# A change to a kernel

A Trainium2 kernel in raw Bass. Each change is traced through the code before it is run; then its result is given, and at the end why.

## The inputs

The reference program's inputs, by name, type and shape:

~~~text
x: float32 [6250, 128]
src: int32 [200000]
dst: int32 [200000]
edge_weight: float32 [200000]
L0_gnn_weight: float32 [3, 128, 128]
L0_gnn_w_ih: float32 [384, 128]
L0_gnn_w_hh: float32 [384, 128]
L0_gnn_b_ih: float32 [384]
L0_gnn_b_hh: float32 [384]
L1_gnn_W0: float32 [128, 128]
L1_gnn_b0: float32 [128]
L1_gnn_W1: float32 [128, 128]
L1_gnn_b1: float32 [128]
L1_gnn_W2: float32 [128, 128]
L1_gnn_b2: float32 [128]
~~~

## The kernel

This version passes the check below. Parts that the changes do not touch are left out, as marked.

~~~python
from contextlib import ExitStack
import concourse.bass as bass
from concourse import mybir
F32 = mybir.dt.float32
I32 = mybir.dt.int32
I16 = mybir.dt.int16
F16 = mybir.dt.float16
BF16 = mybir.dt.bfloat16
ALU = mybir.AluOpType
ACT = mybir.ActivationFunctionType
P = 128
N_NODES = 6250
# ... lines 13 to 22 left out
TILES = -(-N_NODES // P)
NODES = TILES * P
FULL = N_NODES // P
TAIL = N_NODES - FULL * P
GROUPS = 14
GW = NODES // GROUPS
# ... lines 29 to 39 left out
ROW_BUFS = 10
# ... lines 41 to 43 left out
RUNS = len(RUN_LENGTHS)
REST = RUN_PAIRS - (RUNS - 1) * P
assert 2 * REST == P
ROUNDS = sum(RUN_LENGTHS)
# ... lines 48 to 51 left out
WIN = 2
SLOTS = P
SHARE = SLOTS // WIN
OWN = SHARE - 1
LANES = 112
# ... lines 57 to 66 left out
BUFS = 2
UNIT = 4
UNITS = BATCH // UNIT
WPARTS = 3
KINDS = 1 + WPARTS
SPAN = WIN * LANES
STRIP_BATCHES = SUB // WIN // BATCH
STRIPS_PER_GATHER = SPAN // SUB
BATCHES = STRIPS_PER_GATHER * STRIP_BATCHES
# ... lines 76 to 78 left out
PT = TILES // PAIRS
# ... lines 80 to 84 left out
CHUNK = 4
CHUNKS = [(c, min(CHUNK, TILES - c)) for c in range(0, TILES, CHUNK)]
NC = len(CHUNKS)
SECOND_BANKS = [1, 2, 3, 5] * 3 + [1]
THIRD_BANKS = [6, 7, 6, 7, 0, 6, 7, 0, 6, 7, 6, 7, 6]
def gnn_program(nc, x, src, dst, firsts, nodes, edges, edge_weight, gnn_w, w_ih, w_hh, b_ih, b_hh,
                W0, b0, W1, b1, W2, b2, out):
    ctx = ExitStack()
    with ctx:
        def sb(name, shape, dt=F32):
            return ctx.enter_context(nc.sbuf_tensor(name, shape, dt))
        def sem(name):
            return ctx.enter_context(nc.semaphore(name))
# ... lines 98 to 100 left out
        x_keep = nc.dram_tensor("x_keep", [P, NODES], F32).ap()
# ... lines 102 to 108 left out
        xT = sb("xT", [P, NODES])
# ... lines 110 to 113 left out
        Y = sb("Y", [P, TILES, P])
        ring_flat = sb("ring", [P, (WIN * STRIPS_PER_GATHER + 1) * ROW])[:, :]
        ident = sb("ident", [P, P])
# ... lines 117 to 157 left out
        take_now = sb("take_now", [LANES, WIN], I32)
# ... lines 159 to 166 left out
        own_row = sb("own_row", [LANES, WIN, GATHERS], I32)
        own_key = sb("own_key", [LANES, WIN, GATHERS + 1])
        own_lo = sb("own_lo", [LANES, WIN, GATHERS + 1])
# ... lines 170 to 191 left out
        src_r, dst_r = fallback(0, I32), fallback(1, I32)
        w_r, same, both, junk = (fallback(i) for i in range(2, 6))
        tjunk = fallback(6, F32, STRIPS - 1)
        ps = ctx.enter_context(nc.psum_tensor("ps", [P, 8, 512], F32))
# ... lines 196 to 201 stand in the diff
        s_bv = sem("s_bv")
        s_scw = sem("s_scw")
        s_scc = sem("s_scc")
        s_scattered = sem("s_scattered")
        s_slab = [sem(f"s_slab{s}") for s in range(SLABS)]
        s_used = sem("s_used")
        s_setp = sem("s_setp")
        s_warm = sem("s_warm")
        s_pad = sem("s_pad")
        s_xt = sem("s_xt")
# ... lines 212 to 220 left out
        s_keep = sem("s_keep")
# ... lines 222 to 251 left out
        s_leap = sem("s_leap")
# ... lines 253 to 255 left out
        s_take = sem("s_take")
        s_wsrc = sem("s_wsrc")
        s_own = sem("s_own")
        s_key = sem("s_key")
# ... lines 260 to 273 left out
        s_cola = sem("s_cola")
        s_colv = sem("s_colv")
# ... lines 276 to 302 left out
        s_act = sem("s_act")
        s_mark_dve = sem("s_mark_dve")
        s_mark_pool = sem("s_mark_pool")
        s_mark_pe = sem("s_mark_pe")
# ... lines 307 to 313 stand in the diff
        INDEX_STEPS = 3
        OWN_TILES = 4
        COL_STEPS = 2 * WPARTS
        HOT = 2 + WPARTS
# ... lines 318 to 323 stand in the diff
        START = 1
        FREE = 2
        SC = 8
        SC_FIRST = 11
# ... lines 328 to 336 left out
        def y_base(l, per_first):
            return per_first + NC * (l - 1) if l else 0
# ... lines 339 to 349 left out
        y_flat = Y[:, :, :].rearrange("p t f -> p (t f)")
        ROWS = 3
        widths = [ROWS * LANES, 2 * (2 + WPARTS) * LANES, 5 * SLOTS, 2 * 3 * SLOTS, BUFS * BATCH * P // 2,
# ... lines 353 to 355 left out
        transposed, columns, stages, edges_now, hot_lo, hot, near, run_nodes = (shared[:, starts_at[i]:starts_at[i + 1]] for i in range(8))
        transposed = transposed.rearrange("p (k w) -> p k w", k=ROWS)
        columns = columns.bitcast(BF16).rearrange("p (b k w t) -> p b k w t", b=2, k=2 + WPARTS, t=2)
# ... lines 359 to 383 left out
        def stage(i, dt=F32):
            v = stages[0:LANES, i * SLOTS:(i + 1) * SLOTS]
            return v if dt == F32 else v.bitcast(dt)
        key_now, lo_now, int_now, hits, weights_now = range(5)
        def weights_of(par):
            return edges_now[:, par, :, 1:2].rearrange("p e o -> p (e o)")
        def nodes_of(par, d):
            return edges_now[:, par, d * SHARE:d * SHARE + OWN, 2:3].bitcast(I16)[:, :, 0:1].rearrange("p e o -> p (e o)")
# ... lines 392 to 395 left out
        AGG_BANK, COLUMN_BANK, RZ_BANK, IH_BANK = 4, 5, 6, 7
# ... lines 397 to 410 left out
        def tile_cols(t, n=1):
            return slice(t * P, (t + n) * P)
        block = ctx.enter_context(nc.Block())
        @block.sync
# ... lines 415 to 428 stand in the diff
                        n = (first + l) * GROUPS + g
                        for s, (h0, h1) in enumerate(SLAB_TILES):
                            sp.wait_ge(s_used, SLABS * n + s + 1)
# ... lines 432 to 448 left out
            def store_strips(i, weighted):
                for par in range(2):
                    for b in range(STRIPS_PER_GATHER):
# ... lines 452 to 459 left out
                        else:
                            sp.sem_inc(s_sw[STRIPS_PER_GATHER * par + b], 16)
# ... lines 462 to 465 left out
            def spans_done():
# ... lines 467 to 470 left out
                sp.wait_ge(s_bmm, UNITS * (BUFS + BATCHES * GATHERS))
                sp.wait_ge(s_hot, HOT * BATCHES * GATHERS)
                sp.wait_ge(s_colp, GATHERS + 1)
                sp.wait_ge(s_wsrc, 16 * WIN * (GATHERS + 2))
                for buf in range(2):
                    sp.wait_ge(s_near[buf], 16 * ((GATHERS + 4 - buf) // 2))
                sp.wait_ge(s_colv, COL_STEPS * (GATHERS + 1))
                sp.wait_ge(s_keep, 16)
# ... lines 479 to 481 left out
            with sp.If(fits):
# ... lines 483 to 495 left out
                sp.dma_start(resT, x_keep).then_inc(s_kept, 16)
# ... lines 497 to 528 left out
                sp.dma_start(out[FULL * P:N_NODES, :], res_tile(FULL)[0:TAIL, :]).then_inc(s_out, 16)
                sp.wait_ge(s_out, 16 * (PAIRS + 2))
            with sp.Else():
                spans_done()
                sp.wait_ge(s_fgv, START + GV * GATHERS)
                sp.dma_start(xT[:, :], x_keep).then_inc(s_kept, 16)
# ... lines 535 to 549 left out
                sp.wait_ge(s_keep, 16)
                sp.dma_start(resT, x_keep).then_inc(s_kept, 16)
                layer_streams(adj_w, 0, N_LAYERS)
                layer_streams(adj_c, N_LAYERS, N_LAYERS)
                for j, (c, n) in enumerate(CHUNKS):
# ... lines 555 to 558 left out
                    else:
                        sp.dma_start(out[FULL * P:N_NODES, :], out_buf[0:TAIL, FULL, :]).then_inc(s_out, 16)
                sp.wait_ge(s_out, 16 * NC)
        @block.gpsimd
        def _(pool):
# ... lines 564 to 571 left out
            pool.memset(ident[:, :], 0.0).then_inc(s_const, 1)
            pool.memset(earlier[:, :], 1.0).then_inc(s_const, 1)
            pool.wait_ge(s_const, 2)
            pool.affine_select(out=ident[:, :], in_=ident[:, :], compare_op=ALU.not_equal, fill=1.0,
# ... lines 576 to 593 left out
            pool.iota(own_i[:, :, :], pattern=[[1, WIN], [WIN * LANES, GATHERS]], base=0, channel_multiplier=WIN)\
                .then_inc(s_const, 1)
            pool.memset(own_key[:, :, GATHERS:GATHERS + 1], 0.0).then_inc(s_const, 1)
            pool.memset(own_lo[:, :, GATHERS:GATHERS + 1], 0.0).then_inc(s_const, 1)
            def add_own(t, par):
                pool.tensor_copy(stage(weights_now), weights_of(par)).then_inc(s_own, 1)
# ... lines 600 to 606 stand in the diff
                    ins.then_inc(s_index, 1)
                    pool.wait_ge(s_index, INDEX_STEPS * g + made[0])
                    pool.sem_inc(s_mark_pool, 1)
                pool.wait_ge(s_leap, g + 1)
# ... lines 611 to 616 stand in the diff
                pool.indirect_dma_start(out=near[:, buf, :], out_offset=None,
                                        in_=nodes.rearrange("(e o) -> e o", o=1),
                                        in_offset=bass.IndirectOffsetOnAxis(ap=leap_i[:, buf:buf + 1], axis=0))\
                    .then_inc(s_near[buf], 16)
            def take_places(g, buf):
                pool.wait_ge(s_steps, WIN * (g + 1))
                pool.sem_inc(s_mark_pool, 1)
                pool.tensor_scalar(take_now[:, :], steps_in[:, :], leap_start[:, buf:buf + 1], float(N_EDGES - OWN),
                                   ALU.add, ALU.min).then_inc(s_take, 1)
                pool.wait_ge(s_take, g + 1)
                pool.sem_inc(s_mark_pool, 1)
            def gather(par, d):
                pool.indirect_dma_start(out=edges_now[:, par, d * SHARE:d * SHARE + OWN, :].bitcast(I32)
                                        .rearrange("p e k -> p (e k)"), out_offset=None, in_=edges,
                                        in_offset=bass.IndirectOffsetOnAxis(ap=take_now[:, d:d + 1], axis=0))\
                    .then_inc(s_wsrc, 16)
            def make_columns(t, par):
                made = [0]
                def col_step(ins):
                    made[0] += 1
                    ins.then_inc(s_colv, 1)
                    pool.wait_ge(s_colv, COL_STEPS * t + made[0])
                    pool.sem_inc(s_mark_pool, 1)
                pool.wait_ge(s_cola, t + 1)
                pool.sem_inc(s_mark_pool, 1)
                def twice(v):
                    return v.rearrange("p k (w o) -> p k w o", o=1)
                rest = transposed[:, 2:3, :]
                col_step(pool.tensor_copy(columns[:, par, 0:2, :, :],
                                          twice(transposed[:, 0:2, :]).to_broadcast([P, 2, LANES, 2])))
                for p in range(WPARTS):
                    part = columns[:, par, 2 + p:3 + p, :, :]
                    col_step(pool.tensor_copy(part, twice(rest).to_broadcast([P, 1, LANES, 2])))
                    if p < WPARTS - 1:
                        col_step(pool.tensor_tensor(twice(rest), twice(rest), part[:, :, :, 0:1], ALU.subtract))
                assert made[0] == COL_STEPS
            for par in range(2):
# ... lines 654 to 673 stand in the diff
                    pool.wait_ge(s_key, OWN_TILES + KEY_STEPS * (t + 2))
                    pool.wait_ge(s_colp, t + 1)
                    pool.sem_inc(s_mark_pool, 1)
                    add_own(t + 1, 1 - par)
                    take_places(t + 2, par)
                    if isinstance(t, int) and 0 <= t + 2 - (GATHERS - RUN_SPANS) < RUN_SPANS:
# ... lines 680 to 683 left out
                    if isinstance(t, int) and t == GATHERS - 3:
                        pool.dma_start(takes.rearrange("(s p) -> p s", p=LANES), span_take, allow_slow_non_contiguous=True)\
                            .then_inc(s_shuf, 16)
                    if isinstance(t, int) and t == GATHERS - 2:
                        deal_takes()
                    if isinstance(t, int) and t == GATHERS - 1:
                        gather_runs()
                    for d, k in enumerate(FETCH_AT):
                        pool.wait_ge(s_bmm, UNITS * (BUFS + BATCHES * t + k))
                        pool.sem_inc(s_mark_pool, 1)
                        gather(par, d)
                    make_columns(t + 1, 1 - par)
                    near_rows(t + 3, 1 - par)
                    pool.wait_ge(s_bmm, UNITS * (BUFS + BATCHES * t + NEAR_AT))
                    pool.sem_inc(s_mark_pool, 1)
                    gather_near(1 - par)
# ... lines 700 to 722 left out
            for buf in range(2):
                pool.wait_ge(s_near[buf], 16 * ((GATHERS + 4 - buf) // 2))
# ... lines 725 to 748 left out
            with pool.Else():
                pool.wait_ge(s_zero, 16 * 2 * STRIPS)
                with pool.Fori(0, BLOCKS) as b:
                    pool.wait_ge(s_bv, START + BV * (b + 1))
                    pool.sem_inc(s_mark_pool, 1)
# ... lines 754 to 759 left out
                    pool.sem_inc(s_scattered, 1)
        @block.tensor
        def _(pe):
            pe.sem_inc(s_used, SLABS)
            pe.sem_inc(s_used_h, 2 * HALVES)
            pe.sem_inc(s_evac, FREE)
            pe.sem_inc(s_act, FREE)
            pe.sem_inc(s_gate, FREE)
            for s in (s_gv, s_rz, s_n, s_ye, s_ye1, s_bv, s_scattered, s_frz, s_fgv, s_fn, s_fev, s_fgate, s_norm0, s_norm1):
                pe.sem_inc(s, START)
            pe.sem_inc(s_bmm, UNITS * BUFS)
            pe.sem_inc(s_bev, EV * UNITS)
            for s in (*s_sw, *s_sh):
                pe.sem_inc(s, 16)
            pe.sem_inc(s_cent, AHEAD)
            pe.wait_ge(s_const, N_CONST)
            def node_major(layer, w):
                for j, (c, n) in enumerate(CHUNKS):
                    pe.wait_ge(s_ye, START + NC * layer + max(j - 1, 0))
                    for k in range(n):
                        to, xt = ps[:, 6 + j % 2, k * P:(k + 1) * P], xT[:, tile_cols(c + k)]
                        if w is None:
                            mm = pe.transpose(to, xt, ident[:, :])
                        else:
                            mm = pe.matmul(to, xt, w, start=True, stop=True)
                    mm.then_inc(s_yp, 1)
                pe.wait_ge(s_ye, START + NC * layer + NC)
                pe.sem_inc(s_mark_pe, 1)
            def node_chunks(layer, lo, hi, banks):
                for j in range(lo, hi):
                    c, n = CHUNKS[j]
                    users = [i for i in range(j) if banks[i] == banks[j]]
                    if users:
                        pe.wait_ge(s_ye, START + NC * (layer - 1) + users[-1] + 1)
# ... lines 794 to 797 left out
                    for k in range(n):
                        mm = pe.transpose(ps[:, banks[j], k * P:(k + 1) * P], xT[:, tile_cols(c + k)], ident[:, :])
                    mm.then_inc(s_yp, 1)
            def aggregate(n, bank, last=True, slabs=range(SLABS), chunks_of=None, chunks_in_bank=0,
                          skipped=0):
                pe.wait_ge(s_evac, n + 1)
                for s in slabs:
                    h0, h1 = SLAB_TILES[s]
                    pe.wait_ge(s_slab[s], 16 * (n - skipped + 1))
                    for h in range(h0, h1):
                        if chunks_of is not None and (h % CHUNK == 0 or h == h0):
                            pe.wait_ge(s_ye, START + NC * (chunks_of - 1) + max(h // CHUNK + 1, chunks_in_bank))
                        mm = pe.matmul(ps[:, bank, 0:GW], Y[:, h, :], slab(s)[:, :, h - h0, :],
                                       start=(h == 0), stop=(last and h == TILES - 1))
                    mm.then_inc(s_used, 1)
            def gates(n, par, g):
# ... lines 814 to 816 left out
                pe.wait_ge(s_gv, START + GV * (n - 1) + 2 if isinstance(n, int) else START + GV * n)
# ... lines 818 to 822 left out
            def gru_layers(first, layers):
                with pe.Fori(0, layers) as l:
# ... lines 825 to 828 left out
                    pe.sem_inc(s_mark_pe, 1)
# ... lines 830 to 839 left out
            def layer_norm(which):
# ... lines 841 to 848 left out
                for g in range(GROUPS):
                    pe.wait_ge(s_sq, which * GROUPS + g + 1)
                    mm = pe.matmul(ps[:, 2, 0:GW], row_averager[:, GROUPS - 1 - g:GROUPS - 1 - g + P], group(y_flat, g),
                                   start=(g == 0), stop=(g == GROUPS - 1))
                mm.then_inc(s_var, 1)
# ... lines 854 to 859 left out
            def flip_runs(layer, group):
# ... lines 861 to 864 left out
                for d in range(WIN):
                    for run in range(RUNS - 1):
                        lo, hi = max(run * P, q0), min((run + 1) * P, q0 + GW // WIN)
                        if lo < hi:
                            c = d * GW // WIN + lo - q0
                            mm = pe.matmul(ps[:, bank, c:c + hi - lo], run_sums[:, run, d, :], ident[:, lo - run * P:hi - run * P],
                                           start=True, stop=True)
                    if group == GROUPS - 1:
                        c = (d + 1) * GW // WIN - REST
                        for half in range(2):
                            lanes = slice(half * REST, (half + 1) * REST)
                            mm = pe.matmul(ps[:, bank, c:c + REST], run_sums[:, RUNS - 1, d, :], ident[:, lanes],
                                           start=(half == 0), stop=(half == 1))
                mm.then_inc(s_flipr, 1)
# ... lines 879 to 899 left out
            def last_gru_layer():
# ... lines 901 to 911 left out
                for i in range(DENSE // 2):
# ... lines 913 to 921 left out
                    if i < DENSE // 2 - 1:
                        aggregate(n0 + 2 * i + 2, 0, skipped=SKIPPED)
                        if i == 0:
                            pe.wait_ge(s_sc, 9)
                            pe.transpose(ps[:, 7, 0:P], w_row[:, :], ident[:, :]).then_inc(s_bnd, 1)
# ... lines 927 to 937 left out
            def flip_sums(p, banks):
# ... lines 939 to 947 left out
                for bank, (k0, k1) in zip(banks, PAIR_CHUNKS):
                    for k in range(k0, k1):
                        mm = pe.transpose(ps[:, bank, (k - k0) * P:(k - k0 + 1) * P], xT[:, tile_cols(PT * p + k)],
                                          ident[:, :])
                mm.then_inc(s_flip0, 1)
            def first_messages(lo, hi):
                for c in range(lo, hi):
                    p, part = divmod(c, 2)
# ... lines 956 to 969 left out
                    for k in range(k0, k1):
                        mm = pe.matmul(ps[:, bank, (k - k0) * P:(k - k0 + 1) * P], xT[:, tile_cols(PT * p + k)], wcur[:, :],
                                       start=True, stop=True)
                    mm.then_inc(s_yp1, 1)
            def messages(l):
                pe.wait_ge(s_norm0, START + TILES)
                for j, (c, n) in enumerate(CHUNKS):
# ... lines 977 to 979 left out
                    for k in range(n):
                        mm = pe.matmul(ps[:, 2 + j % 6, k * P:(k + 1) * P], xT[:, tile_cols(c + k)],
                                       wT[:, 2 * N_LAYERS + l, :], start=True, stop=True)
                    mm.then_inc(s_yp1, 1)
# ... lines 984 to 987 left out
            def halves_of_group(l, i, par, parts, fresh=False):
                for s in parts:
                    h0, h1 = HALF_TILES[s]
                    pe.wait_ge(s_slab_h[HALVES * par + s], 16 * (PAIRS * l + i + 1))
                    for h in range(h0, h1):
# ... lines 993 to 999 left out
                        for part in (Y_high, Y_low):
                            mm = pe.matmul(ps[:, par, 0:GW], part[:, h, :], counts_slab(par, s)[:, :, h - h0, :],
                                           start=(h == 0 and part is Y_high), stop=(h == TILES - 1 and part is Y_low))
                    mm.then_inc(s_used_h, 1)
# ... lines 1004 to 1006 left out
            def flip_out(p, c):
# ... lines 1008 to 1011 left out
                for k in range(k0, k1):
                    mm = pe.transpose(ps[:, 4 + c, (k - k0) * P:(k - k0 + 1) * P], xT[:, tile_cols(PT * p + k)], ident[:, :])
                mm.then_inc(s_flip1, 1)
# ... lines 1015 to 1046 left out
            def slots_to_partitions(t):
                pe.wait_ge(s_own, OWN_STEPS * (t + 1))
                for kind, v in enumerate((key_now, lo_now, weights_now)):
                    mm = pe.transpose(ps[:, COLUMN_BANK, kind * LANES:(kind + 1) * LANES], stage(v),
                                      ident[0:LANES, 0:LANES])
                mm.then_inc(s_colp, 1)
            def build_unit(n, buf, a):
                pe.wait_ge(s_bev, EV * (UNITS * n + a + 1))
                for w in range(a * UNIT, (a + 1) * UNIT):
                    for part in range(WPARTS):
                        for d in range(WIN):
                            slots = slice(d * SHARE, (d + 1) * SHARE)
                            sums = psum_unit(a)[:, d, :, w % UNIT, :]
                            if part == 0:
                                rhs = hot[slots, buf, w, 0:2, 0:TILES]
                            else:
                                rhs = hot[slots, buf, w, 1 + part, 0:TILES]
                                sums = sums[:, 1, :]
                            mm = pe.matmul(sums, hot_lo[slots, buf, w, :], rhs,
                                           start=(part == 0), stop=(part == WPARTS - 1))
                mm.then_inc(s_bmm, 1)
            def add_tiles(slot, lo, hi):
                for h in range(lo, hi):
                    mm = pe.matmul(ps[:, AGG_BANK, 0:SPAN], Y[:, h, :],
                                   strip_w[:, bass.ds(slot, 1), :, h, :].rearrange("p o b c -> p (o b) c"),
                                   start=(h == 0), stop=(h == TILES - 1))
                    if h == TILES - 1:
                        mm.then_inc(s_fagg, 1)
            def fused_gates(n):
                xg = xT[:, bass.ds(n * SPAN, SPAN)]
                pe.wait_ge(s_fev, START + n + 1)
                pe.wait_ge(s_frz, START + 2 * n)
                pe.wait_ge(s_fgv, START + GV * n)
                for c in range(2):
                    half = ps[:, RZ_BANK, c * SPAN:(c + 1) * SPAN]
                    pe.matmul(half, wT[:, c, :], agg_span, start=True, stop=False)
# ... lines 1083 to 1092 stand in the diff
                        fused_gates(n_gates)
                    pe.wait_ge(s_hot, HOT * (n + 1))
                    for a in range(UNITS):
                        build_unit(n, k % BUFS, a)
                    if k == FIRST_BATCH:
                        pe.wait_ge(s_fev, t)
                        pe.wait_ge(s_bev, EV * UNITS * (1 + BATCHES * t))
                    if k >= FIRST_BATCH:
                        lo, hi = (TILES * (k + e - FIRST_BATCH) // (BATCHES - FIRST_BATCH) for e in range(2))
                        add_tiles(slot, lo, hi)
            pe.wait_ge(s_in, 16 * N_IN)
            for j in range(12):
# ... lines 1105 to 1132 stand in the diff
            pe.wait_ge(s_fev, GATHERS)
            pe.wait_ge(s_bev, EV * UNITS * (1 + BATCHES * GATHERS))
            add_tiles(0, 0, SH)
            fused_gates(GATHERS - 2)
            pe.wait_ge(s_cola, GATHERS + 1)
            pe.wait_ge(s_found, 3)
            pe.matmul(ps[0:1, COLUMN_BANK, 0:1], covered[:, 0:1], ones[0:LANES, :], start=True, stop=False)
            pe.matmul(ps[0:1, COLUMN_BANK, 0:1], covered[:, 1:2], ones[0:LANES, :], start=False, stop=False)
# ... lines 1141 to 1148 left out
            with pe.Else():
# ... lines 1150 to 1167 left out
                for j, (c, n) in enumerate(CHUNKS):
# ... lines 1169 to 1171 left out
                    for k in range(n):
                        mm = pe.transpose(ps[:, 4 + j % 4, k * P:(k + 1) * P], xT[:, tile_cols(c + k)], ident[:, :])
                    mm.then_inc(s_outp, 1)
        @block.scalar
        def _(act):
            for t, b in ((bih, b_ih), (bhh, b_hh)):
                for c in range(3):
                    act.dma_start(t[:, c:c + 1], b[c * P:(c + 1) * P].rearrange("(p o) -> p o", o=1))\
                       .then_inc(s_in, 16)
            for k, b in enumerate((b0, b1, b2)):
                act.dma_start(bg[:, k:k + 1], b.rearrange("(p o) -> p o", o=1)).then_inc(s_in, 16)
            act.wait_ge(s_const, N_CONST)
            act.activation(warm[:, :], eps_t[:, :], ACT.Sigmoid).then_inc(s_warm, 1)
            def evac(n, par, skipped=0):
                act.wait_ge(s_used, SLABS * (n - skipped + 2))
                act.wait_ge(s_gate, n + 1)
                act.activation(by_unit(aggS[par]), natural(ps[:, par, 0:GW]), ACT.Copy).then_inc(s_evac, 1)
            def evac_runs(layer, group):
# ... lines 1190 to 1192 left out
                act.activation(aggS[bank].rearrange("p (w d) -> p d w", d=WIN),
                               ps[:, bank, 0:GW].rearrange("p (d w) -> p d w", d=WIN), ACT.Copy).then_inc(s_evac, 1)
            def keep_rows(layer):
                act.wait_ge(s_ye, START + NC * (layer + 1))
                act.dma_start(y_rows.rearrange("(p t) f -> p t f", t=TILES), Y[:, :, :]).then_inc(s_rows, 16)
# ... lines 1198 to 1211 left out
            def take_chunks(layer, lo, hi, banks):
                for j in range(lo, hi):
                    c, n = CHUNKS[j]
                    act.wait_ge(s_yp, NC * (layer - 1) + j + 1)
# ... lines 1216 to 1232 left out
            def layer_norm(which):
                with act.Fori(0, GROUPS) as g:
                    act.wait_ge(s_cent, AHEAD + which * GROUPS + g + 1)
                    act.activation(group(y_flat, g), group(xT, g), ACT.Square).then_inc(s_sq, 1)
# ... lines 1237 to 1248 left out
            def first_highs(lo, hi):
                for c in range(lo, hi):
                    p, part = divmod(c, 2)
# ... lines 1252 to 1376 left out
            def take_columns(t):
                act.wait_ge(s_colp, t + 1)
                act.activation(transposed, ps[:, COLUMN_BANK, 0:ROWS * LANES].rearrange("p (k w) -> p k w", k=ROWS), ACT.Copy)\
                   .then_inc(s_cola, 1)
            def fused_evac(n):
                act.wait_ge(s_fagg, n + 1)
                act.wait_ge(s_fgate, START + n)
                act.activation(by_unit(agg_span), natural(ps[:, AGG_BANK, 0:SPAN]), ACT.Copy).then_inc(s_fev, 1)
            def fused_sigmoids(n):
                act.wait_ge(s_fgate, START + n + 1)
                act.wait_ge(s_fgv, START + GV * n)
                for c, to in enumerate((r_t, z_t)):
                    act.activation(to[:, 0:SPAN], ps[:, RZ_BANK, c * SPAN:(c + 1) * SPAN], ACT.Sigmoid,
                                   bias=brz[:, c:c + 1]).then_inc(s_frz, 1)
            def fused_tanh(n):
                act.wait_ge(s_fgv, START + GV * n + 2)
# ... lines 1393 to 1402 stand in the diff
                        act.wait_ge(s_colv, COL_STEPS * (t + 1))
                        take_columns(t + 1)
                    if n_gates is not None and k == RZ_AT:
# ... lines 1406 to 1408 left out
                    n = BATCHES * t + k
                    b, part = divmod(k, STRIP_BATCHES)
                    if part == 0:
                        act.wait_ge(s_sh[b], 16 * (t + 1))
                        act.wait_ge(s_sw[STRIPS_PER_GATHER * par + b], 16 * (use + 1))
                    for a in range(UNITS):
                        act.wait_ge(s_bmm, UNITS * (BUFS + n) + a + 1)
                        c0 = (part * UNITS + a) * UNIT * WIN
                        for kind, strip in enumerate((strip_h[:, b, :, :], strip_w[:, 1 - par, b, :, :])):
                            act.activation(strip[:, :, c0:c0 + UNIT * WIN].rearrange("p h (d j) -> p d h j", d=WIN),
                                           psum_unit(a)[:, :, kind, :, :].rearrange("p d j h -> p d h j"), ACT.Copy)\
                               .then_inc(s_bev, 1)
            def tiles_of(bank, lo, hi):
                return ps[:, bank, lo * P:hi * P].rearrange("p (c f) -> p c f", f=P)
# ... lines 1423 to 1429 stand in the diff
            for l, bank in enumerate((3, 6, 7)):
                act.wait_ge(s_mp, l + 1)
                if l:
# ... lines 1433 to 1444 stand in the diff
            with act.Fori(0, GATHERS // 2 - 1) as i:
                for par in range(2):
                    evac_span(2 * i + 2 + par, par, i + 1, 2 * i + par)
# ... lines 1448 to 1457 left out
            with act.Else():
# ... lines 1459 to 1462 left out
                with act.Fori(0, GROUPS) as g:
                    act.wait_ge(s_norm, g + 1)
                    act.activation(group(resT, g), group(xT, g), ACT.Copy).then_inc(s_res, 1)
                act.wait_ge(s_res, GROUPS)
                with act.Fori(0, N_LAYERS) as l:
                    act.wait_ge(s_cur, 2 * (l + 1))
                    with act.Fori(0, GROUPS // 2) as i:
                        for par in range(2):
                            g = 2 * i + par
                            act.wait_ge(s_agg, l * GROUPS + g + 1)
                            act.activation(by_unit(xT[:, bass.ds(g * GW, GW)]), natural(ps[:, par, 0:GW]), ACT.Relu, bias=bcur[:, 0:1])\
# ... lines 1474 to 1481 left out
        def _(dve):
            dve.memset(Y[:, FULL, :], 0.0).then_inc(s_pad, 1)
            def take_node_major(layer):
                for j, (c, n) in enumerate(CHUNKS):
                    dve.wait_ge(s_yp, NC * layer + j + 1)
# ... lines 1487 to 1497 left out
            def blend(n, g):
                xg = xT[:, bass.ds(g * GW, GW)]
                dve.wait_ge(s_n, START + n + 1)
                dve.tensor_tensor(xg, xg, n_t, ALU.subtract).then_inc(s_gv, 1)
# ... lines 1502 to 1529 left out
            def add_rows(layer, slot, part=range(SLOT_NEXT)):
                first = rounds_by(slot)
                for i in range(first + part.start, min(first + part.stop, rounds_by(slot + 1))):
                    run = min(i // RUN, RUNS - 1)
                    r = i - RUN_STARTS[run]
                    buf, done = i % ROW_BUFS, WIN * (ROUNDS * layer + i)
                    dve.wait_ge(s_row[buf], 16 * (len(range(buf, ROUNDS, ROW_BUFS)) * layer + i // ROW_BUFS + 1))
# ... lines 1537 to 1553 left out
            def layer_norm(which):
                with dve.Fori(0, GROUPS) as g:
                    dve.tensor_tensor(group(xT, g), group(xT, g), group(resT, g), ALU.add).then_inc(s_sum, 1)
# ... lines 1557 to 1564 left out
                for g in range(GROUPS):
                    dve.wait_ge(s_spread, which * GROUPS + g + 1)
                    dve.tensor_tensor(group(xT, g), group(xT, g), ps[:, g % 4, 0:GW], ALU.mult).then_inc(s_norm, 1)
            def one(t):
                return t.rearrange("p o f -> p (o f)")
            def sc_step(l, k, ins):
                ins.then_inc(s_sc, 1)
# ... lines 1572 to 1594 left out
            def statistics(p, banks):
                dve.wait_ge(s_flip0, p + 1)
                dve.wait_ge(s_norm0, START + PT * p)
                dve.sem_inc(s_mark_dve, 1)
# ... lines 1599 to 1602 left out
                dve.sem_inc(s_mark_dve, 1)
# ... lines 1604 to 1613 left out
            def blend_and_sum(n, g):
                blend(n, g)
                dve.wait_ge(s_gv, START + GV * (n + 1))
                dve.tensor_tensor(group(xT, g), group(xT, g), group(resT, g), ALU.add).then_inc(s_sum0, 1)
            def first_lows(lo, hi):
                for c in range(lo, hi):
                    p, part = divmod(c, 2)
                    k0, k1 = PAIR_CHUNKS[part]
                    dve.wait_ge(s_yh, PT * p + k1)
                    for k in range(k0, k1):
                        t = PT * p + k
                        dve.scalar_tensor_tensor(out=Y_low[:, t, :], in0=ps[:, Y_BANKS[c], (k - k0) * P:(k - k0 + 1) * P],
                                                 scalar=scales[:, t:t + 1], in1=Y_high[:, t, :], op0=ALU.mult,
                                                 op1=ALU.subtract).then_inc(s_ye1, 1)
# ... lines 1628 to 1662 left out
            def finish(p, c):
# ... lines 1664 to 1670 left out
                dve.sem_inc(s_mark_dve, 1)
# ... lines 1672 to 1674 left out
                dve.sem_inc(s_mark_dve, 1)
# ... lines 1676 to 1682 left out
            def count_layers():
                for l in range(N_LAYERS):
                    if l:
# ... lines 1686 to 1691 left out
                        for j, (c, n) in enumerate(CHUNKS):
                            dve.wait_ge(s_yh, y_base(l, TILES) + j + 1)
                            dve.scalar_tensor_tensor(out=Y_low[:, c:c + n, :],
                                                     in0=ps[:, 2 + j % 6, 0:n * P].rearrange("p (t f) -> p t f", f=P),
                                                     scalar=scale[:, 0:1].bitcast(F32), in1=Y_high[:, c:c + n, :],
                                                     op0=ALU.mult, op1=ALU.subtract).then_inc(s_ye1, 1)
                    if l < N_LAYERS - 1:
                        with dve.Fori(0, GROUPS) as g:
                            dve.wait_ge(s_act, FREE + l * GROUPS + g + 1)
                            dve.sem_inc(s_mark, 1)
                            dve.tensor_reduce(x_tops[:, bass.ds(g, 1)], group(xT, g), mybir.AxisListType.X, ALU.max)\
# ... lines 1703 to 1712 left out
                       .then_inc(s_norm1, 1)
            def by_share(v):
                return v.rearrange("p (d e) -> p d e", e=SHARE)
            def count_leaps(g):
# ... lines 1717 to 1723 stand in the diff
            def count_steps(g, buf, use):
# ... lines 1725 to 1731 stand in the diff
                    dve.tensor_scalar(counted[:, 0:REACH], near[:, buf, :], bases[:, d, bass.ds(g, 1)], 0.0, ALU.is_lt,
                                      ALU.add, accum_out=steps_in[:, d:d + 1]).then_inc(s_steps, 1)
            def make_keys(t, par):
                made = [OWN_TILES]
                def key_step(ins):
                    made[0] += 1
                    ins.then_inc(s_key, 1)
                    dve.wait_ge(s_key, KEY_STEPS * t + made[0])
                def gathered(v):
                    return by_share(v)[:, :, 0:OWN]
                dve.wait_ge(s_wsrc, 16 * WIN * (t + 1))
                for d in range(WIN):
                    key_step(dve.tensor_scalar(by_share(stage(hits))[:, d, 0:OWN], nodes_of(par, d), bases[:, d, bass.ds(t, 1)],
                                               0.0, ALU.is_equal, ALU.add, accum_out=found[:, d, bass.ds(t, 1)]))
                key_step(dve.tensor_scalar(stage(int_now, I32), sources_of(par), 7, None, ALU.logical_shift_right))
                key_step(dve.scalar_tensor_tensor(out=gathered(stage(key_now)), in0=gathered(stage(hits)),
                                                  scalar=float(-FOREIGN), in1=gathered(stage(int_now, I32)),
                                                  op0=ALU.mult, op1=ALU.add))
# ... lines 1750 to 1755 stand in the diff
                dve.wait_ge(s_fn, START + n)
                dve.wait_ge(s_frz, START + 2 * n + 1)
                dve.scalar_tensor_tensor(out=t, in0=ps[:, IH_BANK, SPAN:2 * SPAN], scalar=bhh[:, 2:3], in1=r,
                                         op0=ALU.add, op1=ALU.mult).then_inc(s_fgv, 1)
# ... lines 1760 to 1762 left out
            def fused_blend(n):
                xg = xT[:, bass.ds(n * SPAN, SPAN)]
                dve.wait_ge(s_fn, START + n + 1)
                dve.tensor_tensor(xg, xg, n_t[:, 0:SPAN], ALU.subtract).then_inc(s_fgv, 1)
# ... lines 1767 to 1771 left out
            def hot_span(t, par, use, n_gates):
                dve.wait_ge(s_colv, COL_STEPS * (t + 1))
                for k in range(BATCHES):
# ... lines 1775 to 1779 left out
                    if k == LEAPS_AT:
                        count_leaps(t + 3)
# ... lines 1782 to 1785 left out
                    n = BATCHES * t + k
                    buf = k % BUFS
                    dve.wait_ge(s_bmm, UNITS * (n + 1))
                    dve.tensor_tensor(in_pairs(hot[:, buf, :, 0, :]), every_window(iota_key, WIDE),
                                      values(par, 0, k, WIDE), ALU.is_equal).then_inc(s_hot, 1)
                    dve.tensor_tensor(in_pairs(hot_lo[:, buf, :, :]), every_window(iota_lo, P),
                                      values(par, 1, k, P), ALU.is_equal).then_inc(s_hot, 1)
                    dve.wait_ge(s_hot, HOT * n + 1)
                    for part in range(WPARTS):
                        dve.tensor_tensor(in_pairs(hot[:, buf, :, 1 + part, :]), in_pairs(hot[:, buf, :, 0, :]),
                                          values(par, 2 + part, k, WIDE), ALU.mult).then_inc(s_hot, 1)
            dve.wait_ge(s_bases, 1)
            dve.wait_ge(s_first, 16)
            count_leaps(0)
            dve.wait_ge(s_const, N_CONST)
            real = slice(0, GATHERS)
            dve.tensor_scalar(own_tile[:, :, :], own_i[:, :, :], 7, None, ALU.logical_shift_right).then_inc(s_key, 1)
            dve.tensor_scalar(own_row[:, :, :], own_i[:, :, :], P - 1, None, ALU.bitwise_and).then_inc(s_key, 1)
            dve.wait_ge(s_key, 2)
# ... lines 1805 to 1814 stand in the diff
            dve.tensor_tensor(brz[:, :], bih[:, 0:2], bhh[:, 0:2], ALU.add).then_inc(s_brz, 1)
            dve.wait_ge(s_keep, 16)
            with dve.Fori(0, GATHERS // 2 - 1) as i:
                for par in range(2):
                    hot_span(2 * i + 2 + par, par, i + 1, 2 * i + par)
            dve.wait_ge(s_key, OWN_TILES + KEY_STEPS * (GATHERS + 1))
# ... lines 1821 to 1851 left out
            with dve.Else():
# ... lines 1853 to 1857 left out
                with dve.Fori(0, BLOCKS) as b:
# ... lines 1859 to 1862 left out
                    def step(ins):
                        done[0] += 1
                        ins.then_inc(s_bv, 1)
# ... lines 1866 to 1899 left out
                    dve.sem_inc(s_mark_dve, 1)
# ... lines 1901 to 1934 left out
~~~

## The check

Each version is built for the chip and then run in the instruction-level simulator with its race detector on. The run must end, and the outputs must be finite and agree with the reference within bounds. A version can fail by a data race, a semaphore race, a deadlock, NaN or inf, wrong values, a read of memory that it has not written, or a refusal by the build. The simulator fills memory that was never written with NaN and refuses most reads of bytes that still belong to an earlier tile.

## Change 1, to the kernel above

~~~diff
--- before.py
+++ after.py
@@ -196,6 +196,7 @@
         s_bases = sem("s_bases")
         s_const = sem("s_const")
         s_in = sem("s_in")
+        s_xin = sem("s_xin")
         s_zfill = sem("s_zfill")
         s_zero = sem("s_zero")
         s_ld = [sem(f"s_ld{i}") for i in range(5)]
@@ -307,7 +308,7 @@
         GV = 5
         EV = 2
         BV = 23
-        N_IN = 17
+        N_IN = 15
         N_CONST = 16
         AHEAD = 2
         KEY_STEPS = 6
@@ -318,6 +319,7 @@
         KEYS_AT, STEPS_AT, LEAPS_AT = 2, 4, 10
         TRANSPOSE_AT = 8
         FETCH_AT = 6, 9
+        X_AT = 8
         NEAR_AT = 12
         OWN_STEPS = 3
         RZ_AT, MIX_AT, TANH_AT, BLEND_AT = 2, 5, 5, 8
@@ -415,14 +417,15 @@
         def _(sp):
             sp.dma_start(firsts_s[:, :], firsts.rearrange("(o b) -> o b", o=1).to_broadcast([LANES, LEAPS]))\
               .then_inc(s_first, 16)
-            sp.wait_ge(s_pad, 1)
-            sp.dma_start(Y[:, 0:FULL, :], x[0:FULL * P, :].rearrange("(t p) f -> p t f", p=P)).then_inc(s_in, 16)
-            sp.dma_start(Y[0:TAIL, FULL, :], x[FULL * P:N_NODES, :]).then_inc(s_in, 16)
             sp.dma_start(gru_raw[:, 0:3, :], w_ih.rearrange("(c p) f -> p c f", p=P)).then_inc(s_in, 16)
             sp.dma_start(gru_raw[:, 3:6, :], w_hh.rearrange("(c p) f -> p c f", p=P)).then_inc(s_in, 16)
             for k, w in enumerate((W0, W1, W2)):
                 sp.dma_start(w_raw[:, k, :], w).then_inc(s_in, 16)
             sp.dma_start(gw[:, :, :], gnn_w.rearrange("l i o -> i l o")).then_inc(s_in, 16)
+            sp.wait_ge(s_wsrc, 2 * 16 * WIN)
+            sp.wait_ge(s_pad, 1)
+            sp.dma_start(Y[:, 0:FULL, :], x[0:FULL * P, :].rearrange("(t p) f -> p t f", p=P)).then_inc(s_xin, 16)
+            sp.dma_start(Y[0:TAIL, FULL, :], x[FULL * P:N_NODES, :]).then_inc(s_xin, 16)
             def layer_streams(adj, first, layers):
                 with sp.Fori(0, layers) as l:
                     with sp.Fori(0, GROUPS) as g:
@@ -600,7 +603,7 @@
                 for to, own in ((key_now, own_key), (lo_now, own_lo)):
                     slots = stage(to).rearrange("p (d e) -> p d e", e=SHARE)[:, :, OWN:SHARE]
                     pool.tensor_copy(slots, own[:, :, bass.ds(t, 1)]).then_inc(s_own, 1)
-            def near_rows(g, buf):
+            def near_rows(g, buf, fetch=False):
                 made = [0]
                 def index_step(ins):
                     made[0] += 1
@@ -611,6 +614,8 @@
                 pool.sem_inc(s_mark_pool, 1)
                 index_step(pool.tensor_scalar(leap_f[:, :], n_leaps[:, :], -1.0, float(LAST_LEAP), ALU.add, ALU.min))
                 index_step(pool.tensor_scalar(leap_i[:, buf:buf + 1], leap_f[:, :], 0.0, float(LEAP), ALU.max, ALU.mult))
+                if fetch:
+                    gather_near(buf)
                 index_step(pool.tensor_scalar(leap_start[:, buf:buf + 1], leap_f[:, :], 0.0, float(LEAP), ALU.max, ALU.mult))
                 assert made[0] == INDEX_STEPS
             def gather_near(buf):
@@ -654,20 +659,16 @@
                 pool.memset(edges_now[:, par, :, :], 0.0).then_inc(s_zero_hot, 1)
             pool.wait_ge(s_zero_hot, 2)
             for g in range(2):
-                near_rows(g, g)
-                gather_near(g)
+                near_rows(g, g, fetch=True)
             take_places(0, 0)
             for d in range(WIN):
                 gather(0, d)
-            near_rows(2, 0)
-            gather_near(0)
-            pool.wait_ge(s_key, OWN_TILES + KEY_STEPS)
+            near_rows(2, 0, fetch=True)
+            pool.wait_ge(s_wsrc, 16 * WIN)
             pool.sem_inc(s_mark_pool, 1)
-            add_own(0, 0)
             take_places(1, 1)
-            gather(1, 0)
-            make_columns(0, 0)
-            gather(1, 1)
+            for d in range(WIN):
+                gather(1, d)
             def prepare_spans(i):
                 for par in range(2):
                     t = 2 * i + par
@@ -1083,10 +1084,21 @@
                     pe.matmul(half, wT[:, 3 + c, :], xg, start=False, stop=True)
                 pe.matmul(ps[:, IH_BANK, 0:SPAN], wT[:, 2, :], agg_span, start=True, stop=True)
                 pe.matmul(ps[:, IH_BANK, SPAN:2 * SPAN], wT[:, 5, :], xg, start=True, stop=True).then_inc(s_fgate, 1)
+            def turn_inputs(j):
+                c, n = CHUNKS[j]
+                if j == 0:
+                    pe.wait_ge(s_xin, 32)
+                if j >= 2:
+                    pe.wait_ge(s_xt, j - 1)
+                for h in range(c, c + n):
+                    mm = pe.transpose(ps[:, 6 + j % 2, (h - c) * P:(h - c + 1) * P], Y[:, h, :], ident[:, :])
+                mm.then_inc(s_setp, 1)
             def build_span(t, slot, n_gates):
                 pe.wait_ge(s_cola, t + 1)
                 for k in range(BATCHES):
                     n = BATCHES * t + k
+                    if isinstance(t, int) and n - X_AT < NC:
+                        turn_inputs(n - X_AT)
                     if k == TRANSPOSE_AT:
                         slots_to_partitions(t + 1)
                     if k == GATES_AT and n_gates is not None:
@@ -1105,28 +1117,23 @@
                 raw = (gru_raw, w_raw, gw)[max(0, j // 3 - 1)][:, j if j < 6 else j % 3, :]
                 mm = pe.transpose(ps[:, j // 4, (j % 4) * P:(j % 4 + 1) * P], raw, ident[:, :])
             mm.then_inc(s_wtp, 1)
-            slots_to_partitions(0)
             pe.wait_ge(s_wt, 2)
             for l, bank in enumerate((3, 6, 7)):
                 pe.matmul(ps[:, bank, 0:3 * P], gw_turned[:, l, :], ih_turned, start=True, stop=True).then_inc(s_mp, 1)
+            slots_to_partitions(0)
             pe.wait_ge(s_wt, 5)
             pe.wait_ge(s_me, N_LAYERS)
             pe.wait_ge(s_cola, 1)
             for k in range(BATCHES):
-                if k < NC:
-                    c, n = CHUNKS[k]
-                    if k >= 2:
-                        pe.wait_ge(s_xt, k - 1)
-                    for h in range(c, c + n):
-                        mm = pe.transpose(ps[:, 6 + k % 2, (h - c) * P:(h - c + 1) * P], Y[:, h, :], ident[:, :])
-                    mm.then_inc(s_setp, 1)
+                if k >= X_AT:
+                    turn_inputs(k - X_AT)
                 if k == TRANSPOSE_AT:
                     slots_to_partitions(1)
                 pe.wait_ge(s_hot, HOT * (k + 1))
                 for a in range(UNITS):
                     build_unit(k, k % BUFS, a)
+            build_span(1, 1, None)
             pe.wait_ge(s_xt, NC)
-            build_span(1, 1, None)
             with pe.Fori(0, GATHERS // 2 - 1) as i:
                 with pe.Fori(0, 2) as slot:
                     build_span(2 * i + slot + 2, slot, 2 * i + slot)
@@ -1393,10 +1400,15 @@
                 act.activation(n_t[:, 0:SPAN], t_t[:, 0:SPAN], ACT.Tanh).then_inc(s_fn, 1)
             def evac_span(t, par, use, n_gates):
                 for k in range(BATCHES):
-                    if isinstance(t, int) and t == 0 and k < NC:
-                        c, n = CHUNKS[k]
-                        act.wait_ge(s_setp, k + 1)
-                        act.activation(xT[:, tile_cols(c, n)], ps[:, 6 + k % 2, 0:n * P], ACT.Copy).then_inc(s_xt, 1)
+                    if isinstance(t, int):
+                        j = BATCHES * t + k - X_AT
+                        if 0 <= j < NC:
+                            c, n = CHUNKS[j]
+                            act.wait_ge(s_setp, j + 1)
+                            act.activation(xT[:, tile_cols(c, n)], ps[:, 6 + j % 2, 0:n * P], ACT.Copy).then_inc(s_xt, 1)
+                        if j == NC:
+                            act.wait_ge(s_xt, NC)
+                            act.dma_start(x_keep, xT[:, :]).then_inc(s_keep, 16)
                     if n_gates is not None and k == 0:
                         fused_evac(n_gates)
                     if k == TRANSPOSE_AT:
@@ -1423,7 +1435,6 @@
             act.wait_ge(s_wtp, 1)
             act.activation(ih_turned, ps[:, 0, 0:3 * P], ACT.Copy).then_inc(s_wt, 1)
             act.activation(gw_turned, tiles_of(2, 1, 4), ACT.Copy).then_inc(s_wt, 1)
-            take_columns(0)
             act.activation(wT[:, 3:4, :], tiles_of(0, 3, 4), ACT.Copy).then_inc(s_wt, 1)
             act.activation(wT[:, 4:8, :], tiles_of(1, 0, 4), ACT.Copy).then_inc(s_wt, 1)
             act.activation(wT[:, 8:9, :], tiles_of(2, 0, 1), ACT.Copy).then_inc(s_wt, 1)
@@ -1433,12 +1444,11 @@
                     act.activation(m_later[:, l - 1, :], ps[:, bank, 0:3 * P], ACT.Copy).then_inc(s_me, 1)
                 else:
                     act.activation(wT[:, 0:3, :], tiles_of(bank, 0, 3), ACT.Copy).then_inc(s_me, 1)
+            take_columns(0)
             act.wait_ge(s_me, N_LAYERS)
             act.dma_start(m_keep[0], wT[:, 0:3, :].rearrange("p c f -> p (c f)")).then_inc(s_mkept, 16)
             act.dma_start(m_keep[1:N_LAYERS].rearrange("l p f -> p l f"), m_later).then_inc(s_mkept, 16)
             evac_span(0, 0, 0, None)
-            act.wait_ge(s_xt, NC)
-            act.dma_start(x_keep, xT[:, :]).then_inc(s_keep, 16)
             evac_span(1, 1, 0, None)
             act.wait_ge(s_brz, 1)
             act.wait_ge(s_mkept, 32)
@@ -1717,7 +1727,7 @@
                 if not isinstance(g, int) or g:
                     dve.wait_ge(s_index, INDEX_STEPS * g)
                     dve.wait_ge(s_leap, g)
-                if not isinstance(g, int) or g > 2:
+                if not isinstance(g, int) or g >= 2:
                     dve.wait_ge(s_steps, WIN * g)
                 dve.tensor_scalar(counted[:, :], firsts_s[:, :], bases[:, 0, bass.ds(g, 1)], 0.0, ALU.is_lt, ALU.add,
                                   accum_out=n_leaps[:, :]).then_inc(s_leap, 1)
@@ -1725,7 +1735,7 @@
                 dve.wait_ge(s_near[buf], 16 * (use + 1))
                 if not isinstance(g, int) or g:
                     dve.wait_ge(s_take, g)
-                dve.wait_ge(s_leap, max(g, 2) + 1 if isinstance(g, int) else g + 1)
+                dve.wait_ge(s_leap, max(g, 1) + 1 if isinstance(g, int) else g + 1)
                 for d in range(WIN):
                     if not isinstance(g, int) or g or d:
                         dve.wait_ge(s_steps, WIN * g + d)
@@ -1750,6 +1760,29 @@
                 key_step(dve.tensor_scalar(stage(int_now, I32), sources_of(par), P - 1, None, ALU.bitwise_and))
                 key_step(dve.tensor_copy(stage(lo_now), stage(int_now, I32)))
                 assert made[0] == OWN_TILES + KEY_STEPS
+            def first_own():
+                dve.tensor_copy(stage(weights_now), weights_of(0)).then_inc(s_own, 1)
+                for to, own in ((key_now, own_key), (lo_now, own_lo)):
+                    slots = by_share(stage(to))[:, :, OWN:SHARE]
+                    dve.tensor_copy(slots, own[:, :, 0:1]).then_inc(s_own, 1)
+            def first_columns():
+                made = [0]
+                def col_step(ins):
+                    made[0] += 1
+                    ins.then_inc(s_colv, 1)
+                    dve.wait_ge(s_colv, made[0])
+                def twice(v):
+                    return v.rearrange("p k (w o) -> p k w o", o=1)
+                dve.wait_ge(s_cola, 1)
+                rest = transposed[:, 2:3, :]
+                col_step(dve.tensor_copy(columns[:, 0, 0:2, :, :],
+                                         twice(transposed[:, 0:2, :]).to_broadcast([P, 2, LANES, 2])))
+                for p in range(WPARTS):
+                    part = columns[:, 0, 2 + p:3 + p, :, :]
+                    col_step(dve.tensor_copy(part, twice(rest).to_broadcast([P, 1, LANES, 2])))
+                    if p < WPARTS - 1:
+                        col_step(dve.tensor_tensor(twice(rest), twice(rest), part[:, :, :, 0:1], ALU.subtract))
+                assert made[0] == COL_STEPS
             def fused_mix(n):
                 r, t = r_t[:, 0:SPAN], t_t[:, 0:SPAN]
                 dve.wait_ge(s_fgate, START + n + 1)
@@ -1805,10 +1838,12 @@
             dve.tensor_scalar(own_key[:, :, real], own_tile[:, :, :], float(-FOREIGN), None, ALU.add).then_inc(s_key, 1)
             dve.tensor_copy(own_lo[:, :, real], own_row[:, :, :]).then_inc(s_key, 1)
             count_leaps(1)
-            count_leaps(2)
             count_steps(0, 0, 0)
             count_steps(1, 1, 0)
+            count_leaps(2)
             make_keys(0, 0)
+            first_own()
+            first_columns()
             hot_span(0, 0, 0, None)
             hot_span(1, 1, 0, None)
             dve.wait_ge(s_wtp, 1)
~~~

### Trace

1. Hunks in order.
 - New semaphore `s_xin`. `N_IN` goes from 17 to 15. New `X_AT = 8`.
 - SP: both loads of `x` into `Y` move behind `s_wsrc >= 64` and `s_pad`, and count on `s_xin`.
 - Pool: `near_rows` may call `gather_near` before its third index step. The first span's `add_own` and `make_columns` go. The `s_key` wait becomes `s_wsrc >= 32`.
 - PE: `turn_inputs` (banks 6, 7; `s_setp`, `s_xt`) is spread over spans 0 and 1, `slots_to_partitions(0)` moves behind the `gw` products, and the `s_xt` wait moves after span 1.
 - ACT: the `xT` copies and the `x_keep` store follow that spread, and `take_columns(0)` moves later.
 - DVE: new thresholds in `count_leaps` and `count_steps`, `first_own` and `first_columns` are added, and `count_leaps(2)` moves behind `count_steps(1, ...)`.

2. `s_in`. SP now adds 2 for `gru_raw`, 3 for `w_raw` and 1 for `gw`, which is 6. ACT adds 6 biases and 3 of `bg`, which is 9. The total is 15, so PE's `16 * N_IN` = 240 is met exactly.

3. Who now proves that `Y` is loaded? The PE transposes are behind `if j == 0: pe.wait_ge(s_xin, 32)`, and 32 is the full sum of two DMAs; the Trainium skill says only the full increment means all data landed. `add_tiles` in `build_span(1, ...)` comes later on PE than `turn_inputs(0)`. The padded rows come from DVE's `s_pad` memset, and SP still waits for it before both loads.

4. Batch numbers. TILES = 49, so NC = 13. The batch size is not printed, but BATCHES times BATCH is LANES = 112. The old code placed 13 chunks under `k < NC` and `NEAR_AT` is 12, so BATCHES = 14 (BATCH = 8) fits.
 Span 0 turns chunks 0..5 at k = 8..13. Span 1 has n - 8 = 6..12 at k = 0..6. ACT uses j = 14t + k - 8 and gets the same pairs, and at t = 1, k = 7, j = 13 it issues the `x_keep` store once. Symbolic t skips both.

5. Banks 6 and 7. Their earlier use is the `gw` products; PE waits `s_me >= N_LAYERS` before span 0. Chunk j >= 2 waits `s_xt >= j - 1`, so chunk j - 2 has been copied out: at j = 2 the value is 1, at j = 6 it is 5, at j = 12 it is 11. `fused_gates` uses the same banks, but spans 0 and 1 have `n_gates` None, and `s_xt >= NC` stands before the loop. No bank conflict remains.

6. Can PE and ACT block each other there? PE at k = 10 needs `s_xt` 1, which ACT gives at its k = 8 before any evacuation of that batch. ACT at span 1, k = 0 needs `s_setp` 7. PE gives it first thing in that span, after `s_cola >= 2`, which ACT raised at k = 8 of span 0. The order is acyclic.

7. `xT` being stored while changed. DVE waits `s_keep >= 16` after `hot_span(1, ...)` and before the loop that blends into `xT`. ACT issues that store at k = 7 of span 1, without need of anything DVE does after that wait.

8. SP's wait for 64 on `s_wsrc`: could a fifth gather satisfy it in place of the fourth? The fifth is in `prepare_spans` at t = 0, behind `pool.wait_ge(s_key, OWN_TILES + KEY_STEPS * 2)`. Those steps are `make_keys(1, ...)`, which begins with `s_wsrc >= 64` on DVE. Thus only four gathers can bring 64. Likewise gathers three and four come after Pool saw 32, so DVE's wait for 32 in `make_keys(0, 0)` has two possible contributors only.
 Nor does SP starve: the first four gathers need only Pool, DVE's counts and DMA.

9. `take_now` is rewritten by `take_places(1, 1)` after `s_wsrc >= 32`, when gathers one and two have finished reading it. `take_places(2, 0)` follows the `s_key` wait of step 8. `edges_now` half 1 was zeroed before under `s_zero_hot`, and half 0 is not touched by the earlier gathers.

10. DVE's count order.
 - `count_leaps(1)`: `s_index` 3, `s_leap` 1.
 - `count_steps(0)`: `s_near[0]` 16, `s_leap` max(0,1)+1 = 2, so `counted` is free.
 - `count_steps(1)`: `s_near[1]` 16, `s_take` 1, `s_steps` 2.
 - `count_leaps(2)`: `s_index` 6, `s_leap` 2, `s_steps` 4 through the changed `g >= 2`.
 - In span 0, `count_steps(2)` needs `s_leap` 3, and `count_leaps(3)` needs `s_index` 9 and `s_steps` 6.
 With the old limit of 3 for `count_steps(0)` this order would block; the new `max(g, 1)` matches it.
 Pool supplies the rest: two `near_rows`, `take_places(0, 0)` on `s_steps` 2, two gathers, `near_rows(2, 0)` on `s_leap` 3. No cycle appears.

11. The earlier `gather_near` reads `leap_i`, written by the second index step, whose completion `index_step` awaits. For g = 2, `near[:, 0]` is overwritten after `s_steps >= 2`, hence after `count_steps(0)` read it and after the old gather read `leap_i`. `leap_start[:, 0]` had its reader finish at `s_take >= 1`.

12. `first_own`. `make_keys` ends with every key step waited, up to `s_key` 10, which covers `own_key` and `own_lo` (counts 3, 4) as well. Slots are [112, 2, 1] against `own_key[:, :, 0:1]`, equal. The weights come from `edges_now` half 0, after `s_wsrc` 32. It adds 3 = `OWN_STEPS`. Pool's next `add_own` waits `s_colp >= 1`, so increments from two engines on `s_own` stay ordered and PE has read the stages.

13. `first_columns` makes 1 + 3 + 2 = 6 = `COL_STEPS`, each awaited, so the same-engine read hazard that the Trainium skill warns of on DVE is covered. Inputs are SBUF from partition 0, with copies into bf16 and a subtract. Before it: `s_cola >= 1`. Pool's `make_columns(1, ...)` waits `s_cola >= 2`, and ACT takes those columns only after `s_colv >= 6`, so the two producers of `s_colv` are ordered and `transposed` is free.

14. Start-up chain: PE's `slots_to_partitions(0)` needs `s_own` 3 from DVE, ACT's `take_columns(0)` follows its `s_me` copies, and DVE then runs `hot_span`. The printed ACT copies need only PE. DVE later reads `s_wtp`, already raised. What gates `make_keys(1, ...)` inside `hot_span` is left out, but `s_colv >= 6` at its head already implies PE finished with the stages.

15. Weighing. No fault was found. The riskiest new access is the shared use of the key stages and `s_own` by DVE and Pool, closed by `pool.wait_ge(s_colp, t + 1)`; next is SP's wait on `s_wsrc`, closed through `make_keys(1)`. What remains open is in unprinted lines, such as aliases of buffers. The forecast is a pass.

Verdict before the run: it passes the check (chance of passing: 82 in 100).

### Result

The version passed the check. It also gave the right result on a Trainium2 chip.

## Why change 1 passed

A near version failed with a data race:

~~~text
RaceCondition: Single-core race (core 0)
WRITE(take_now) without proper synchronization with prior op READ(take_now) that updates s_wsrc to 16, but this WRITE only waited on s_wsrc >= 0.
Prior Instruction I-854 :  PL DMACopy out=[dt.int32@shared_set+2096:[[8960, 112], [1, 189]]] in=[dt.int32@in_edges_set:[[3, 200000], [1, 3]], dt.int32@take_now_set:[[2, 112], [1, 1]], R[Pool_last_index_852]] queue=qPoolDynamic mode=Copy oob_is_err=True cce_op=AluOpType.bypass single_packet=False ant_dge_precooked=False  update:S[s_wsrc]+=16
[cut]
~~~

From that version to this one:

~~~diff
--- before.py
+++ after.py
@@ -320,5 +320,5 @@
         TRANSPOSE_AT = 8
         FETCH_AT = 6, 9
-        X_AT = 7
+        X_AT = 8
         NEAR_AT = 12
         OWN_STEPS = 3
@@ -661,9 +661,13 @@
             for g in range(2):
                 near_rows(g, g, fetch=True)
-            for g in range(2):
-                take_places(g, g)
-                for d in range(WIN):
-                    gather(g, d)
+            take_places(0, 0)
+            for d in range(WIN):
+                gather(0, d)
             near_rows(2, 0, fetch=True)
+            pool.wait_ge(s_wsrc, 16 * WIN)
+            pool.sem_inc(s_mark_pool, 1)
+            take_places(1, 1)
+            for d in range(WIN):
+                gather(1, d)
             def prepare_spans(i):
                 for par in range(2):
~~~

The weakest place is `take_now`. It is one buffer: `take_places` writes it, and the indirect gathers read it as their index through `ap=take_now[:, d:d + 1]`. In the earlier kernel `take_places(1, 1)` stood behind `pool.wait_ge(s_key, OWN_TILES + KEY_STEPS)`, which is 10. DVE reaches 10 only after `make_keys(0, 0)` has passed its wait for `s_wsrc` 32, so both first gathers had finished.

The change removes that wait so that the second span's gathers start earlier. `pool.wait_ge(s_wsrc, 16 * WIN)` replaces it: 32 is the full sum of the only two gathers issued by then.

The near version ran `take_places(g, g)` and its gathers in a plain loop. The `s_steps` wait inside `take_places` says nothing about the gathers. The message names this pair: a write of `take_now` against the `DMACopy` I-854 that raises `s_wsrc` to 16, with the writer having waited only for 0. That is the first gather. The `X_AT` hunk touches neither side.

The deciding rule comes from the message and agrees with the Trainium skill's DMA page: a DMA's completion semaphore is the ordering a kernel has, not its place on a queue. The passing version gave the right result on the chip; the near version there: not run.

The trace in hindsight. Step 9 decided it: `take_now` is rewritten only "after `s_wsrc >= 32`". Step 8 supports it, since no third gather can be issued before Pool has seen 32. The last step ranked the key stages and `s_own` as riskiest, while the near run broke on `take_now`; both were closed by printed lines.

One clause of step 9 is false: it says half 0 of `edges_now` is not touched by the earlier gathers, but `gather(0, d)` writes `edges_now[:, 0, ...]`, which is half 0. What holds is that gathers one and two do not touch half 1, which gathers three and four write, so the verdict is not affected. Step 4 rests on an unprinted `BATCH`, but the printed lines force 14: a `BATCH` of 4 gives 28 and `turn_inputs` would run past 13 chunks, and 16 gives 6, below the fetch at 9. Step 14 rests partly on the left-out body of `hot_span`. The simulator pass settles the doubt about unprinted aliases and calls for the checker, and the chip run gave the right result.

To carry over. When a change moves the rewrite of an index buffer ahead of a wait on another engine's progress, check whether that wait also proved that the indirect DMAs reading the buffer had finished, and look for a wait on their full completion count in its place.
